# A change to a kernel

A Trainium2 kernel in raw Bass. Each change is traced through the code before it is run; then its result is given, and at the end why.

## The inputs

From the reference program:

~~~python
kernel_name = 'mk_adaln_d2_jaxref_r8_ef5b47'
~~~

The reference program's inputs, by name, type and shape:

~~~text
L0_attn_x: float32 [4, 512, 128]
L0_attn_W_q: float32 [128, 128]
L0_attn_W_dkv: float32 [128, 32]
L0_attn_W_uk: float32 [32, 128]
L0_attn_W_uv: float32 [32, 128]
L0_attn_W_o: float32 [128, 128]
L0_attn_ln_gamma: float32 [32]
L0_attn_ln_beta: float32 [32]
L0_ffn_Wr: float32 [128, 8]
L0_ffn_br: float32 [8]
L0_ffn_W1: float32 [8, 128, 256]
L0_ffn_b1: float32 [8, 256]
L0_ffn_W2: float32 [8, 256, 128]
L0_ffn_b2: float32 [8, 128]
L0_c: float32 [4, 128]
L0_wmod: float32 [128, 768]
L1_attn_w_attn: float32 [384, 128]
L1_attn_b_attn: float32 [384]
L1_attn_la_attn: float32 [32, 128]
L1_attn_lb_attn: float32 [384, 32]
L1_attn_w_proj: float32 [128, 128]
L1_attn_b_proj: float32 [128]
L1_attn_la_proj: float32 [32, 128]
L1_attn_lb_proj: float32 [128, 32]
L1_ffn_Wr: float32 [128, 8]
L1_ffn_W1: float32 [8, 128, 512]
L1_ffn_b1: float32 [8, 512]
L1_ffn_W2: float32 [8, 512, 128]
L1_ffn_b2: float32 [8, 128]
L1_c: float32 [4, 128]
L1_wmod: float32 [128, 768]
~~~

## The kernel

This version passes the check below. Parts that the changes do not touch are left out, as marked.

~~~python
from contextlib import ExitStack
import numpy as np
import concourse.bass as bass
from concourse import mybir
ALU = mybir.AluOpType
ACT = mybir.ActivationFunctionType
AX = mybir.AxisListType.X
F32 = mybir.dt.float32
BF16 = mybir.dt.bfloat16
U32 = mybir.dt.uint32
LAYERS = 2
B, T, C = 4, 512, 128
P = 128
NI = T // P
NT = B * NI
NH, HD = 16, 8
GH = 4
NG = NH // GH
STEPS = B * NG
LAT = 32
RANK = 32
NE = 8
FC = (2, 4)
CAPACITY = int(T / NE * 1.25)
EPS = 1e-5
SCALE = 1.0 / float(np.sqrt(HD))
FAR = 1e4
MASKED = -1e30
VW = HD + 1
VROW = NH * VW + 32 - VW
Q_PARTS = (0, 1, 0, 1, 0, 2)
K_PARTS = (0, 1, 1, 0, 2, 0)
MAX_ROW = HD * len(Q_PARTS)
HALF = 64
P_SLOTS = 20
W_SLOTS = 4
ST_UNITS = 10
PAIR_UNITS = (((0, 0, 0),), ((0, 1, 0), (0, 3, 384)), ((1, 0, 0),), ((1, 1, 0), (1, 3, 384)),
              ((0, 2, 0), (1, 2, 256)))
def build(nc, a, out):
    with ExitStack() as ctx:
        def sb(name, shape, dt=F32):
            return ctx.enter_context(nc.sbuf_tensor(name, shape, dt))
        def sem(name):
            return ctx.enter_context(nc.semaphore(name))
# ... lines 46 to 49 left out
        ident = sb("ident", [P, P])
# ... lines 51 to 53 left out
        before = sb("before", [P, P], BF16)
# ... lines 55 to 58 left out
        cosT = sb("cosT", [P, T])
        sinT = sb("sinT", [P, T])
        cT = sb("cT", [P, LAYERS * B])
        silu = sb("silu", [P, 3, LAYERS * B])
        modT = sb("modT", [P, LAYERS, 6, B])
# ... lines 64 to 110 left out
        wmod = pw[:, 0:3, :].rearrange("p a (b n) -> p (a b n)", b=1).rearrange("p (l n) -> p l n", l=LAYERS)
        silu_bc = pw[:, 3:5, :].rearrange("p a (m n) -> p (a m) n", n=P)
# ... lines 113 to 137 left out
        NS = NE * CAPACITY
# ... lines 139 to 145 left out
        bank = [ctx.enter_context(nc.psum_tensor(f"bank{i}", [P, 512], F32)) for i in range(3)]
        pair = [ctx.enter_context(nc.psum_tensor(f"pair{i}", [P, 2, 512], F32)) for i in range(2)]
        pvb = ctx.enter_context(nc.psum_tensor("pvb", [P, 512], F32))
        scr_q = nc.dram_tensor("scr_q", (B, NH, HALF, T), BF16, kind="Internal").ap()
        scr_k = nc.dram_tensor("scr_k", (B, NH, HALF, T), BF16, kind="Internal").ap()
        scr_m = nc.dram_tensor("scr_m", (B, NG, 48, P), BF16, kind="Internal").ap()
        ld_x = [sem(f"ld_x{b}") for b in range(B)]
        ld_small, ld_mod, ld_attn, ld_moe = sem("ld_small"), sem("ld_mod"), sem("ld_attn"), sem("ld_moe")
        ld_latent = sem("ld_latent")
        ld_exp = [sem(f"ld_exp{k}") for k in range(W_SLOTS)]
        tails, pool_init = sem("tails"), sem("pool_init")
        act_silu, dve_silu, setup = sem("act_silu"), sem("dve_silu"), sem("setup")
        swapped, factors, updated = sem("swapped"), sem("factors"), sem("updated")
        pair_full = sem("pair_full")
        bank_full = sem("bank_full")
# ... lines 161 to 164 left out
        rotated, biased, split, v_ready = sem("rotated"), sem("biased"), [sem(f"split_{n}") for n in "qk"], sem("v_ready")
# ... lines 166 to 178 left out
        summed, stored = sem("summed"), sem("stored")
        REDUCTIONS = (1, 3, 4, 6, 7)
        SMALL = ["cT", "ident", "identb", "mask_q", "mask_k", "before", "ones", "tail_q", "tail_k", "cosT", "sinT",
                 "iota8", "iota_s"]
        smalls = dict(ident=ident, identb=identb, mask_q=mask_q, mask_k=mask_k, before=before, ones=ones,
                      tail_q=tail_q, tail_k=tail_k, cosT=cosT, sinT=sinT, cT=cT, iota8=iota8, iota_s=iota_s)
        n_mod = 16 * (2 + LAYERS)
        n_small = 16 * (len(SMALL) - 2)
        wq_in = a["L0_attn_W_q"]
        attn_loads = [
            (wq[:, 0, :], wq_in), (wuk[:, 0, :], a["L0_attn_W_uk"]), (wuv[:], a["L0_attn_W_uv"]),
            (wdkv[:], a["L0_attn_W_dkv"]), (lnlat[:], a["lnlat"]), (wqkv[:], a["w_attnT"]),
            (la_attn[:], a["L1_attn_la_attn"]), (lb_attn[:], a["lb_attnT"]), (la_proj[:], a["L1_attn_la_proj"]),
# ... lines 192 to 200 left out
        w1_1 = w1[:].rearrange("p (e n) -> p e n", e=W_SLOTS)
        w2_1 = w2[:].rearrange("p (e k n) -> p e k n", e=W_SLOTS, k=FC[1])
        block = ctx.enter_context(nc.Block())
        @block.sync
        def _(sp):
            xv = a["L0_attn_x"].rearrange("b (i p) c -> b p i c", p=P)
            for n in SMALL[:2]:
                sp.dma_start(smalls[n][:], a[n]).then_inc(ld_mod, 16)
            for L in range(LAYERS):
                sp.dma_start(wmod[:, L, :], a[f"L{L}_wmod"]).then_inc(ld_mod, 16)
            for b in range(B):
                sp.dma_start(x[:, b * NI:(b + 1) * NI, :], xv[b]).then_inc(ld_x[b], 16)
            for dst, src in attn_loads[:5]:
                sp.dma_start(dst, src).then_inc(ld_latent, 16)
            for n in SMALL[2:]:
                sp.dma_start(smalls[n][:], a[n]).then_inc(ld_small, 16)
            for dst, src in attn_loads[5:]:
                sp.dma_start(dst, src).then_inc(ld_attn, 16)
            sp.wait_ge(ld_small, n_small)
            for b in range(B):
                for tile_, scr in ((tail_q, scr_q), (tail_k, scr_k)):
                    for h0 in (0, NH // 2):
                        sp.dma_start(scr[b, h0:h0 + NH // 2, MAX_ROW:HALF, :], tile_[:]).then_inc(tails, 16)
            sp.dma_start(w1_0, a["L0_ffn_W1"].rearrange("e p n -> p e n")).then_inc(ld_moe, 16)
            for e in range(NE):
                sp.dma_start(w2_0[:, e], a["L0_ffn_W2"][e].rearrange("(k p) n -> p k n", p=P)).then_inc(ld_moe, 16)
            def load_expert(e):
                k = e % W_SLOTS
                if e >= W_SLOTS:
                    sp.wait_ge(y_split, 5 * (e - W_SLOTS + 1))
                sp.dma_start(w1_1[:, k, :], a["L1_ffn_W1"][e]).then_inc(ld_exp[k], 16)
                sp.dma_start(w2_1[:, k], a["L1_ffn_W2"][e].rearrange("(k p) n -> p k n", p=P))\
                  .then_inc(ld_exp[k], 16)
            def write_parts(L, b):
                for n, (scr, order_) in enumerate(((scr_q, Q_PARTS), (scr_k, K_PARTS))):
                    sp.wait_ge(split[n], 4 * (L * B + b + 1))
                    for r, part in enumerate(order_):
                        sp.dma_start(scr[b, :, r * HD:(r + 1) * HD, :], parts[:, n, part, :])\
                          .then_inc(scr_done[n][b], 16)
            def load_operands(L, b):
                sp.wait_ge(scr_done[0][b], 96 * (L + 1))
                sp.wait_ge(scr_done[1][b], 96 * (L + 1))
                for g in range(NG):
# ... lines 244 to 277 left out
        def _(pool):
            nc.gpsimd.memset(negh[:], -0.5).then_inc(pool_init, 1)
            nc.gpsimd.memset(kop[:, 0, :, :], 0.0).then_inc(pool_init, 1)
            nc.gpsimd.memset(kop[:, 1, :, :], 0.0).then_inc(pool_init, 1)
            nc.gpsimd.memset(vaug[:], 1.0).then_inc(pool_init, 1)
            nc.gpsimd.memset(onesf[:], 1.0).then_inc(pool_init, 1)
            pool.wait_ge(pool_init, 5)
            def stat(L, half, b):
                n = (2 * L + half) * B + b
                pool.wait_ge(ln_mv, NI * (n + 1))
                nc.gpsimd.tensor_scalar(ve[:, b, :], mv[:, b, :, 1], EPS, None, ALU.add).then_inc(ln_ve, 1)
                pool.wait_ge(ln_ve, n + 1)
                nc.gpsimd.tensor_tensor(rstd[:, b, :], ve[:, b, :], negh[:], ALU.pow).then_inc(ln_rstd, 1)
            def lat(b):
                pool.wait_ge(lat_mv, NI * (b + 1))
                nc.gpsimd.tensor_scalar(lve[:], lmv[:, :, 1], EPS, None, ALU.add).then_inc(lat_ve, 1)
                pool.wait_ge(lat_ve, b + 1)
                nc.gpsimd.tensor_tensor(lrstd[:], lve[:], negh[:], ALU.pow).then_inc(lat_rstd, 1)
            def max_turn(L, s):
                b, g = divmod(s, NG)
                gs = L * STEPS + s
                pool.wait_ge(m_copied, gs + 1)
                pool.dma_start(scr_m[b, g], mT[:, s % 2, :]).then_inc(m_out[g], 16)
                pool.wait_ge(m_out[g], 16 * (L * B + b + 1))
                src = scr_m[b, g].rearrange("(r part k) q -> r part k q", r=2, part=3)
                for par in range(2):
                    row = par * HALF + MAX_ROW
                    pool.dma_start(qop[row:row + 3, b % 2, 2 * g:2 * g + 2, :].rearrange("p j (i q) -> p (j i) q", i=NI),
                                   src[par]).then_inc(m_in[g], 16)
            work = dict(stat=stat, lat=lat, max_turn=max_turn)
            for name, *at in ORDER:
                if name in work:
                    work[name](*at)
        @block.scalar
        def _(act):
            nb = [0]
            def next_bank():
                nb[0] += 1
                act.wait_ge(bank_full, nb[0])
                return bank[(nb[0] - 1) % 3]
            def modulation():
                act.wait_ge(ld_mod, n_mod)
                nc.scalar.activation(silu[:, 0, :], cT[:], ACT.Exp, scale=-1.0).then_inc(act_silu, 1)
            def turn(L, half, b):
                src = next_bank()
                act.wait_ge(setup, 2)
                nc.scalar.activation(hT[:, b * T:(b + 1) * T], src[:], ACT.Identity,
                                     scale=modT[:, L, 3 * half + 1, b:b + 1],
                                     bias=modT[:, L, 3 * half, b:b + 1]).then_inc(h_ready, 1)
            def lat_turn(b):
                src = next_bank()
                act.wait_ge(ld_latent, n_latent)
                nc.scalar.activation(latT[:], src[0:LAT, :], ACT.Identity, scale=lnlat[:, 0:1],
                                     bias=lnlat[:, 1:2]).then_inc(latT_ready, 1)
            def bias_qk(b):
                for n in range(2):
                    src = next_bank()
                    act.wait_ge(split[n], 4 * (B + b))
                    nc.scalar.activation(full[:, n, :], src[:], ACT.Identity, bias=bqk[:, n:n + 1])\
                        .then_inc(biased, 1)
            def split_part(L, b, n, k):
# ... lines 339 to 341 left out
                if k == 0:
                    if L == 0:
                        act.wait_ge(rotated, 6 * b + 3 * n + 3)
                    else:
                        act.wait_ge(biased, 2 * b + n + 1)
                    if L * B + b:
                        act.wait_ge(scr_done[n][(b - 1) % B], 96 * (L + (b > 0)))
                    nc.scalar.activation(parts[:, n, 0, :], full[:, n, :], ACT.Copy).then_inc(split[n], 1)
                else:
                    act.wait_ge(split[n], base + 2)
                    nc.scalar.activation(parts[:, n, 1, :], rot[:, n, :], ACT.Copy).then_inc(split[n], 1)
            def scores_k(L, s, u):
                src = next_bank()
                gs = L * STEPS + s
                if u == 0 and gs >= 2:
                    act.wait_ge(pv_done, gs - 1)
                nc.scalar.activation(pw[:, (s % 2) * ST_UNITS + u, :], src[:], ACT.Exp, scale=SCALE)\
                    .then_inc(weights, 1)
            def max_turn(L, s):
                src = next_bank()
                gs = L * STEPS + s
                if gs >= 2:
                    gp = gs - 2
                    act.wait_ge(m_out[gp % NG], 16 * (gp // NG + 1))
                nc.scalar.activation(mT[:, s % 2, :], src[0:48, :].bitcast(BF16)[:, 0:P], ACT.Copy)\
                    .then_inc(m_copied, 1)
            def out_turn(L, b):
                src = next_bank()
                nc.scalar.activation(oT[:], src[:], ACT.Copy).then_inc(oT_ready, 1)
            def weigh_copy(L, s):
                gs = L * STEPS + s
                act.wait_ge(pv_done, gs + 1)
                if gs == 0:
                    act.wait_ge(factors, 4 * LAYERS)
                if gs >= 2:
                    act.wait_ge(o_step, 2 * (gs - 1))
                nc.scalar.activation(oT4[:, gs % 2, :], pvb[:], ACT.Copy).then_inc(pv_copied, 1)
            def route_exp(L, b):
                ts = slice(b * NI, (b + 1) * NI)
                act.wait_ge(exp_in, L * B + b + 1)
                if L == 0:
                    nc.scalar.activation(wk[:, 1, ts], wk[:, 0, ts], ACT.Exp).then_inc(exp_out, 1)
                else:
                    nc.scalar.activation(ex[:, ts, :], lgs[:, ts, :], ACT.Exp).then_inc(exp_out, 1)
            def hidden(n):
                if n == 0:
                    act.wait_ge(ld_attn, n_attn)
                b, e = divmod(n, NE)
                for f in range(FC[0]):
                    src = next_bank()
                    nc.scalar.activation(pw[:, (n % 3) * FC[0] + f, :], src[:], ACT.Relu,
                                         bias=b1[0][:, e, f:f + 1]).then_inc(hidden0, 1)
            def dispatch(b, k):
                src = next_bank()
                nc.scalar.activation(bufT[:, k * 4:(k + 1) * 4, b, :],
                                     src[:, 0:4 * CAPACITY].rearrange("p (e n) -> p e n", e=4), ACT.Identity,
                                     scale=modT[:, 1, 4, b:b + 1], bias=modT[:, 1, 3, b:b + 1])\
                    .then_inc(buf_ready, 1)
            def slots_turn(b, i):
                src = next_bank()
                nc.scalar.activation(slotsT[b][:, :, i * P:(i + 1) * P],
                                     src[0:CAPACITY, :].bitcast(BF16).rearrange("p (e n) -> p e n", e=NE),
                                     ACT.Copy).then_inc(slotsT_ready, 1)
            def expert_hidden(e):
                for f in range(FC[1]):
                    src = next_bank()
                    nc.scalar.activation(hid1[:, e % 2, f, :], src[:, 0:B * CAPACITY], ACT.Relu,
                                         bias=b1[1][:, e, f:f + 1]).then_inc(hidden1, 1)
            def expert_out(e):
                src = next_bank()
                nc.scalar.activation(oT4[:, e % 2, 0:B * CAPACITY], src[:, 0:B * CAPACITY], ACT.Identity,
                                     bias=b2_1[:, e:e + 1]).then_inc(yT_ready, 1)
            work = dict(modulation=modulation, turn=turn, lat_turn=lat_turn, scores_k=scores_k,
                        bias_qk=bias_qk, split_part=split_part, max_turn=max_turn, out_turn=out_turn, weigh_copy=weigh_copy, route_exp=route_exp, hidden=hidden, dispatch=dispatch,
                        slots_turn=slots_turn, expert_hidden=expert_hidden, expert_out=expert_out)
            for name, *at in ORDER:
                if name in work:
                    work[name](*at)
        @block.tensor
        def _(pe):
# ... lines 422 to 424 left out
            def next_pair(*reader):
                n = np_[0] % 2
                np_[0] += 1
                if pair_read[n]:
                    pe.wait_ge(*pair_read[n])
                pair_read[n] = reader
                return pair[n]
            def next_bank(*reader):
                n = nb[0] % 3
                nb[0] += 1
                if bank_read[n]:
                    pe.wait_ge(*bank_read[n])
                bank_read[n] = reader
                return bank[n]
            def modulation():
                pe.wait_ge(ld_mod, n_mod)
                pe.wait_ge(dve_silu, 4)
                u = next_pair(setup, 1)
                for L in range(LAYERS):
                    for j in range(6):
                        last = mm(u[:, 0, L * 24 + j * B:L * 24 + (j + 1) * B], wmod[:, L, j * C:(j + 1) * C],
                                  silu[:, 2, L * B:(L + 1) * B], start=True, stop=True)
                last.then_inc(pair_full, 1)
            def gate_factors(L):
                u = next_pair(factors, 4 * L + 4)
                gw = wmod[:, L, :].rearrange("p (j k c) -> p k j c", j=2, k=3)[:, 2]
                for b in range(B):
                    last = mm(u[:, b // 2, (b % 2) * 256:(b % 2 + 1) * 256], silu_bc[:, L * B + b, :], gw,
                              start=True, stop=True)
                last.then_inc(pair_full, 1)
            def low_rank():
                pe.wait_ge(ld_attn, n_attn)
                u = next_pair(updated, 2)
                mm(u[:, 0, 0:3 * C], la_attn[:], lb_attn[:], start=True, stop=True)
                mm(u[:, 1, 0:C], la_proj[:], lb_proj[:], start=True, stop=True).then_inc(pair_full, 1)
            def turn(L, half, b):
                n = (2 * L + half) * B + b
                if n == 0:
                    pe.wait_ge(ld_small, n_small)
                dst = next_bank(h_ready, n + 1)
                pe.wait_ge(ln_xn, NI * (n + 1))
                for i in range(NI):
                    last = nc.tensor.transpose(dst[:, i * P:(i + 1) * P], xn[:, b * NI + i, :], ident[:])
                last.then_inc(bank_full, 1)
            def lat(b):
                if b == 0:
                    pe.wait_ge(ld_latent, n_latent)
                    pe.wait_ge(swapped, 4)
                u = next_pair(lat_copied, b + 1)
# ... lines 474 to 478 left out
            def rotate_q(b):
                u = next_pair(rotated, 6 * b + 2)
                for v in range(2):
                    last = mm(u[:, v, :], wq[:, v, :], hT[:, b * T:(b + 1) * T], start=True, stop=True)
                last.then_inc(pair_full, 1)
            def lat_turn(b):
                dst = next_bank(latT_ready, b + 1)
                pe.wait_ge(latn_ready, NI * (b + 1))
                for i in range(NI):
                    last = nc.tensor.transpose(dst[0:LAT, i * P:(i + 1) * P], latn[:, i, :], ident[:])
                last.then_inc(bank_full, 1)
            def rotate_k(b):
                u = next_pair(rotated, 6 * b + 5)
                pe.wait_ge(latT_ready, b + 1)
                for v in range(2):
                    last = mm(u[:, v, :], wuk[:, v, :], latT[:], start=True, stop=True)
                last.then_inc(pair_full, 1)
            def bias_qk(b):
                if b == 0:
                    pe.wait_ge(updated, 2)
                pe.wait_ge(h_ready, 2 * B + b + 1)
                for v in range(2):
                    dst = next_bank(biased, 2 * b + v + 1)
                    mm(dst[:], wqkv[:, v * C:(v + 1) * C], hT[:, b * T:(b + 1) * T],
                       start=True, stop=True).then_inc(bank_full, 1)
            def values(L, b):
                u = next_pair(v_ready, NI * (L * B + b + 1))
# ... lines 506 to 509 left out
                    else:
                        last = mm(dst, hT[:, b * T + i * P:b * T + (i + 1) * P], wqkv[:, 2 * C:3 * C],
                                  start=True, stop=True)
                last.then_inc(pair_full, 1)
            def scores_q(L, s, k):
                b, g = divmod(s, NG)
                if k == 0:
                    pe.wait_ge(op_loaded[b % 2][g], 64 * (L * 2 + b // 2 + 1))
                u = next_pair(reduced, 7 * (L * STEPS + s) + REDUCTIONS[k])
                if k < 4:
                    pr, tiles = k // 2, ((3, 0),) if k % 2 == 0 else ((2, 0), (0, 384))
                    jobs = [(2 * pr + v, v, i, c0) for v in range(2) for i, c0 in tiles]
                else:
                    jobs = [(h, h // 2, 1, (h % 2) * 256) for h in range(GH)]
                for h, v, i, c0 in jobs:
                    head = g * GH + h
                    n = (i + 1) * P
                    mm(u[:, v, c0:c0 + n], qop[:, b % 2, head // 2, i * P:(i + 1) * P],
                       kop[:, b % 2, head, 0:n], start=True, stop=False)
                    last = mm(u[:, v, c0 + i * P:c0 + n], identb[:], mask_q[:], start=False, stop=True)
                last.then_inc(pair_full, 1)
            def max_turn(L, s):
                dst = next_bank(m_copied, L * STEPS + s + 1)
                pe.wait_ge(msplit, 4 * (L * STEPS + s + 1))
                tb = dst[0:48, :].bitcast(BF16)[:, 0:P]
                nc.tensor.transpose(tb, mparts[:, s % 2].rearrange("p a b c -> p (a b c)"), identb[:])\
                    .then_inc(bank_full, 1)
            def scores_k(L, s, k):
                b, g = divmod(s, NG)
                if k == 0:
# ... lines 540 to 569 left out
            def normalise(L, s):
                gs = L * STEPS + s
                u = next_pair(o_step, 2 * (gs + 1))
                pe.wait_ge(pv_copied, gs + 1)
                for i in range(NI):
                    last = nc.tensor.transpose(u[:, 0, i * P:(i + 1) * P], oT4[:, gs % 2, i * P:(i + 1) * P],
                                               ident[:])
                last.then_inc(pair_full, 1)
            def out_turn(L, b):
                dst = next_bank(oT_ready, L * B + b + 1)
                pe.wait_ge(o_step, 2 * (L * STEPS + (b + 1) * NG))
                for i in range(NI):
                    last = nc.tensor.transpose(dst[:, i * P:(i + 1) * P], o_nat[:, b % 2, i, :], ident[:])
                last.then_inc(bank_full, 1)
            def project(L, b):
                u = next_pair(gated, 2 * L * B + b + 1)
                pe.wait_ge(oT_ready, L * B + b + 1)
                for i in range(NI):
                    dst = u[:, 0, i * C:(i + 1) * C]
                    last = mm(dst, oT[:, i * P:(i + 1) * P], wo[:, L, :], start=True, stop=(L == 0))
                    if L == 1:
                        last = mm(dst, onesf[:], bproj[:], start=False, stop=True)
                last.then_inc(pair_full, 1)
            def logits(L, b):
                if L * B + b == 0:
                    pe.wait_ge(ld_attn, n_attn)
                u = next_pair(logits_read, L * B + b + 1)
                pe.wait_ge(h_ready, (2 * L + 1) * B + b + 1)
                for i in range(NI):
                    last = mm(u[:, 0, i * NE:(i + 1) * NE], hT[:, b * T + i * P:b * T + (i + 1) * P], wr[:, L, :],
                              start=True, stop=True)
                last.then_inc(pair_full, 1)
            def gate_turn(b):
                u = next_pair(gT_ready, b + 1)
                pe.wait_ge(gate_ready, b + 1)
                for i in range(NI):
                    last = nc.tensor.transpose(u[0:NE, 0, i * P:(i + 1) * P], gate[:, b * NI + i, :], ident[:])
                last.then_inc(pair_full, 1)
            def acc_start(b):
                u = next_pair(acc_started, b + 1)
                pe.wait_ge(gT_ready, b + 1)
                for i in range(NI):
                    last = mm(u[:, 0, i * C:(i + 1) * C], gT[:, i * P:(i + 1) * P], b2_0[:], start=True, stop=True)
                last.then_inc(pair_full, 1)
# ... lines 614 to 622 left out
            def hidden(n):
                if n == 0:
                    pe.wait_ge(ld_moe, 16 * (NE + 1))
                b, e = divmod(n, NE)
                for f in range(FC[0]):
                    dst = next_bank(hidden0, FC[0] * n + f + 1)
                    mm(dst[:], w1_0[:, e, f * P:(f + 1) * P], hT[:, b * T:(b + 1) * T],
                       start=True, stop=True).then_inc(bank_full, 1)
# ... lines 631 to 649 left out
            def slots_turn(b, i):
                dst = next_bank(slotsT_ready, NI * b + i + 1)
                tb = dst[0:CAPACITY, :].bitcast(BF16)
                for e in range(NE):
                    last = nc.tensor.transpose(tb[:, e * P:(e + 1) * P], slots[b % 2][:, i, e, :], identb[:])
                last.then_inc(bank_full, 1)
            def slot_weights(b):
                u = next_pair(slot_w_ready, b + 1)
                pe.wait_ge(gsplit, 4 * (b + 1))
                for e in range(NE):
                    for i in range(NI):
                        last = mm(u[0:CAPACITY, 0, 3 * e:3 * e + 3], slots[b % 2][:, i, e, :],
                                  gparts[:, b * NI + i, e, :], start=(i == 0), stop=(i == NI - 1))
                last.then_inc(pair_full, 1)
            def expert_hidden(e):
                pe.wait_ge(ld_exp[e % W_SLOTS], 32 * (e // W_SLOTS + 1))
                if e == 0:
                    pe.wait_ge(buf_ready, 2 * B)
                for f in range(FC[1]):
                    dst = next_bank(hidden1, FC[1] * e + f + 1)
                    mm(dst[:, 0:B * CAPACITY], w1_1[:, e % W_SLOTS, f * P:(f + 1) * P],
                       bufT[:, e].rearrange("p b n -> p (b n)"), start=True, stop=True).then_inc(bank_full, 1)
            def expert_out(e):
                dst = next_bank(yT_ready, e + 1)
                pe.wait_ge(hidden1, FC[1] * (e + 1))
                for f in range(FC[1]):
                    last = mm(dst[:, 0:B * CAPACITY], w2_1[:, e % W_SLOTS, f, :], hid1[:, e % 2, f, :],
                              start=(f == 0), stop=(f == FC[1] - 1))
                last.then_inc(bank_full, 1)
# ... lines 679 to 714 left out
        def _(v):
            V = nc.vector
            npair = [0]
            def next_pair():
                n = npair[0]
                npair[0] += 1
                v.wait_ge(pair_full, n + 1)
                return pair[n % 2]
            def tiles_of(b):
                return slice(b * NI, (b + 1) * NI)
            def modulation():
                v.wait_ge(act_silu, 1)
                V.tensor_scalar(silu[:, 1, :], silu[:, 0, :], 1.0, None, ALU.add).then_inc(dve_silu, 1)
                v.wait_ge(dve_silu, 1)
                V.reciprocal(silu[:, 0, :], silu[:, 1, :]).then_inc(dve_silu, 1)
                v.wait_ge(dve_silu, 2)
                V.tensor_tensor(silu[:, 2, :], cT[:], silu[:, 0, :], ALU.mult).then_inc(dve_silu, 1)
                v.wait_ge(dve_silu, 3)
                V.tensor_copy(silu_bc[:], silu[:, 2, :].unsqueeze(2).to_broadcast([P, LAYERS * B, P]))\
                    .then_inc(dve_silu, 1)
                u = next_pair()
                V.tensor_copy(modT[:], u[:, 0, 0:48].rearrange("p (l j b) -> p l j b", l=LAYERS, j=6))\
                    .then_inc(setup, 1)
                v.wait_ge(setup, 1)
                V.tensor_scalar(modT[:, :, 1::3, :], modT[:, :, 1::3, :], 1.0, None, ALU.add).then_inc(setup, 1)
            def swap_halves():
                v.wait_ge(ld_latent, n_latent)
                for w in (wq, wuk):
                    wv = w[:].rearrange("p v (h s k) -> p v h s k", s=2, k=HD // 2)
                    for s_ in range(2):
                        V.tensor_copy(wv[:, 1, :, s_, :], wv[:, 0, :, 1 - s_, :]).then_inc(swapped, 1)
            def gate_factors(L):
                u = next_pair()
                uv = u[:].rearrange("p a (b j c) -> p (a b) j c", b=2, j=2)
                if L:
                    v.wait_ge(factors, 4 * L)
                V.tensor_scalar(gsign, uv, 0.0, 2.0, ALU.is_ge, ALU.mult).then_inc(factors, 1)
                v.wait_ge(factors, 4 * L + 1)
                V.scalar_tensor_tensor(out=gabs, in0=gsign, scalar=-1.0, in1=uv,
                                       op0=ALU.add, op1=ALU.mult).then_inc(factors, 1)
                v.wait_ge(factors, 4 * L + 2)
                V.tensor_scalar(gabs, gabs, 0.25, None, ALU.max).then_inc(factors, 1)
                v.wait_ge(factors, 4 * L + 3)
                V.scalar_tensor_tensor(out=gates[:, L * B:(L + 1) * B], in0=gsign, scalar=-1.0,
                                       in1=gabs, op0=ALU.add, op1=ALU.mult).then_inc(factors, 1)
            def low_rank():
                u = next_pair()
                v.wait_ge(ld_attn, n_attn)
                V.scalar_tensor_tensor(out=wqkv[:], in0=u[:, 0, 0:3 * C], scalar=0.5, in1=wqkv[:],
                                       op0=ALU.mult, op1=ALU.add).then_inc(updated, 1)
                V.scalar_tensor_tensor(out=wo[:, 1, :], in0=u[:, 1, 0:C], scalar=0.5, in1=wo[:, 1, :],
                                       op0=ALU.mult, op1=ALU.add).then_inc(updated, 1)
            def stat(L, half, b):
                n = (2 * L + half) * B + b
                if n < B:
# ... lines 770 to 778 left out
            def norm(L, half, b):
                n = (2 * L + half) * B + b
                v.wait_ge(ln_mv, NI * (n + 1))
                v.wait_ge(ln_rstd, n + 1)
                for i in range(NI):
                    t = b * NI + i
                    V.tensor_scalar(xn[:, t, :], x[:, t, :], mv[:, b, i, 0:1], rstd[:, b, i:i + 1],
                                    ALU.subtract, ALU.mult).then_inc(ln_xn, 1)
# ... lines 787 to 798 left out
            def lat_norm(b):
                v.wait_ge(lat_mv, NI * (b + 1))
                v.wait_ge(lat_rstd, b + 1)
                if b:
                    v.wait_ge(latT_ready, b)
                for i in range(NI):
                    V.tensor_scalar(latn[:, i, :], latc[:, i, :], lmv[:, i, 0:1], lrstd[:, i:i + 1],
                                    ALU.subtract, ALU.mult).then_inc(latn_ready, 1)
            def split_part(L, b, n, k):
                if k % 2 == 0:
                    return
                base = 4 * (L * B + b)
                v.wait_ge(split[n], base + k)
                if k == 1:
                    V.tensor_tensor(rot[:, n, :], full[:, n, :], parts[:, n, 0, :], ALU.subtract).then_inc(split[n], 1)
# ... lines 814 to 816 left out
            def rotate(b, n):
                u = next_pair()
                done = 6 * b + 3 * n
                if b or n:
                    v.wait_ge(split[0], 4 * (b + n))
                if b:
                    v.wait_ge(split[1], 4 * b)
                V.tensor_tensor(rot[:, 0, :], u[:, 0, :], cosT[:], ALU.mult).then_inc(rotated, 1)
                V.tensor_tensor(rot[:, 1, :], u[:, 1, :], sinT[:], ALU.mult).then_inc(rotated, 1)
                v.wait_ge(rotated, done + 2)
                V.tensor_tensor(full[:, n, :], rot[:, 0, :], rot[:, 1, :], ALU.add).then_inc(rotated, 1)
            def rotate_q(b):
                rotate(b, 0)
            def rotate_k(b):
                rotate(b, 1)
            def values(L, b):
# ... lines 833 to 837 left out
                for i in range(NI):
                    if L == 0:
                        V.tensor_copy(dst[:, i], src[:, i]).then_inc(v_ready, 1)
                    else:
                        V.tensor_tensor(dst[:, i], src[:, i], bv[:].rearrange("p (h k) -> p h k", k=HD), ALU.add)\
                            .then_inc(v_ready, 1)
            def scores_q(L, s, k):
                u = next_pair()
                gs = L * STEPS + s
                nm = negmax[:, s % 2]
                if k == 0 and gs >= 2:
                    v.wait_ge(msplit, 4 * (gs - 1))
                pr = k // 2
                if k == 4:
                    V.tensor_reduce(nm[:, :, :, 1], u[:].rearrange("p j (r n) -> p r j n", r=2), AX, ALU.max,
                                    negate=True).then_inc(reduced, 1)
                    split_max(gs)
                elif k % 2 == 0:
                    V.tensor_reduce(nm[:, :, pr, 3], u[:], AX, ALU.max, negate=True).then_inc(reduced, 1)
                else:
                    V.tensor_reduce(nm[:, :, pr, 2], u[:, :, 0:384], AX, ALU.max, negate=True)\
                        .then_inc(reduced, 1)
                    V.tensor_reduce(nm[:, :, pr, 0], u[:, :, 384:512], AX, ALU.max, negate=True)\
                        .then_inc(reduced, 1)
# ... lines 862 to 883 left out
            def residual(src, L, half, b):
                n = (2 * L + half) * B + b + 1
                gb = gates[:, L * B + b, half, :].unsqueeze(1).to_broadcast([P, NI, C])
                if n == 1:
                    v.wait_ge(factors, 4 * LAYERS)
                else:
                    v.wait_ge(x_done, n - 1)
                V.tensor_tensor(upd[:], src, gb, ALU.mult).then_inc(gated, 1)
                v.wait_ge(gated, n)
                xb = x[:, tiles_of(b), :]
                V.tensor_tensor(xb, xb, upd[:], ALU.add).then_inc(x_done, 1)
            def project(L, b):
                residual(next_pair()[:, 0, :].rearrange("p (i c) -> p i c", i=NI), L, 0, b)
# ... lines 897 to 915 left out
            def r(ins):
                nroute[0] += 1
                ins.then_inc(route_step, 1)
                v.wait_ge(route_step, nroute[0])
            def bc(col):
                return col.unsqueeze(2).to_broadcast([P, NI, NE])
# ... lines 922 to 955 left out
            def gate_turn(b):
                u = next_pair()
                if b:
                    v.wait_ge(acc_started, b)
                V.tensor_copy(gT[:], u[0:NE, 0, :]).then_inc(gT_ready, 1)
            def acc_start(b):
                u = next_pair()
                V.tensor_copy(acc[:, tiles_of(b), :], u[:, 0, :].rearrange("p (t c) -> p t c", t=NI))\
                    .then_inc(acc_started, 1)
            def position(b):
                u = next_pair()
                v.wait_ge(chosen, 2 * (b + 1))
                V.tensor_tensor(pos[:, tiles_of(b)], u[:, 0, 0:NI * NE].rearrange("p (t e) -> p t e", e=NE),
                                away[:, tiles_of(b)], ALU.add).then_inc(pos_ready, 1)
# ... lines 970 to 982 left out
            def gate_residual(b):
                v.wait_ge(acc_step, NI * NE * (b + 1))
                residual(acc[:, tiles_of(b), :], 0, 1, b)
# ... lines 986 to 1025 left out
            def slot_weights(b):
                u = next_pair()
                V.tensor_reduce(slot_w[0:CAPACITY, :, b], u[0:CAPACITY, 0, 0:3 * NE].rearrange("p (e k) -> p e k", e=NE),
                                AX, ALU.add).then_inc(slot_w_ready, 1)
            def expert_turn(e):
                v.wait_ge(y_turned, e + 1)
# ... lines 1032 to 1046 left out
                V.tensor_copy(dst[:, 1, :], res).then_inc(y_split, 1)
                v.wait_ge(y_split, 5 * e + 4)
                V.tensor_tensor(dst[:, 2, :], res, dst[:, 1, :], ALU.subtract).then_inc(y_split, 1)
            def finish(b):
                v.wait_ge(summed, b + 1)
                residual(pair[b // 2][:, b % 2, :].rearrange("p (i c) -> p i c", i=NI), 1, 1, b)
            work = dict(modulation=modulation, swap_halves=swap_halves, gate_factors=gate_factors,
                        low_rank=low_rank, stat=stat, norm=norm, lat=lat, rotate_q=rotate_q, lat_norm=lat_norm,
                        rotate_k=rotate_k, split_part=split_part, values=values, scores_q=scores_q, normalise=normalise,
                        project=project, logits=logits, route=route,
                        gate_turn=gate_turn, acc_start=acc_start, position=position, outputs=outputs,
                        gate_residual=gate_residual, split_gates=split_gates, split_rows=split_rows,
                        fill_slots=fill_slots, slot_weights=slot_weights, expert_turn=expert_turn, finish=finish)
            for name, *at in ORDER:
                if name in work:
                    work[name](*at)
def with_extras(base, extras):
    out, k = [], 0
    for n, stage in enumerate(base):
        out.append(stage)
        upto = len(extras) * (n + 1) // len(base)
        out += extras[k:upto]
        k = upto
    return out
def norm_stages(L, half, b):
    return [("stat", L, half, b), ("norm", L, half, b), ("turn", L, half, b)]
def split_stages(L, b, n):
    return [("split_part", L, b, n, k) for k in range(4)]
def input_stages(L, b):
    if L == 0:
        return [("lat", b), ("rotate_q", b), ("lat_norm", b)] + split_stages(L, b, 0) + \
               [("lat_turn", b), ("rotate_k", b)] + split_stages(L, b, 1) + [("values", L, b)]
    queries, keys = split_stages(L, b, 0), split_stages(L, b, 1)
    return [("bias_qk", b)] + [stage for two in zip(queries, keys) for stage in two] + [("values", L, b)]
def routing_stages(L, b):
    out = norm_stages(L, 1, b) + [("logits", L, b), ("route_exp", L, b), ("route", L, b)]
    return out + ([("gate_turn", b), ("acc_start", b)] if L == 0 else [("position", b)])
def attention_step(L, s, extras):
    base = []
    later = {0: 0, 2: 1, 4: 2, 6: 3, 8: 4}
    for u in range(ST_UNITS):
        base.append(("scores_k", L, s, u))
        if u in later and s + NG < STEPS:
            base.append(("scores_q", L, s + NG, later[u]))
        if u == 3 and s + NG - 1 < STEPS:
            base.append(("max_turn", L, s + NG - 1))
        if s and u == 3:
            base.append(("weigh", L, s - 1))
        if s and u == 4:
            base.append(("weigh_copy", L, s - 1))
        if s and u == 7:
            base.append(("normalise", L, s - 1))
    return with_extras(base, extras)
def first_scores(L):
    out = []
    for s in range(NG):
        out += [("scores_q", L, s, k) for k in range(5)]
        if s:
            out.append(("max_turn", L, s - 1))
    return out
def attention_stages(L, more):
    out = []
    pending = []
    for s in range(STEPS):
        extras = list(more.get(s, []))
        b, r = divmod(s, NG)
        if b:
            done = routing_stages(L, b - 1)
            extras += {0: [], 1: [("out_turn", L, b - 1)], 2: [("project", L, b - 1)] + done[:1],
                       3: done[1:4]}[r]
        if r == 0 and b > 1:
            extras = routing_stages(L, b - 2)[4:] + extras
        out += attention_step(L, s, extras)
    return out
def tail_stages(L):
    last = routing_stages(L, B - 1)
    return ([("weigh", L, STEPS - 1), ("weigh_copy", L, STEPS - 1)],
            routing_stages(L, B - 2)[4:] + [("normalise", L, STEPS - 1), ("out_turn", L, B - 1),
                                            ("project", L, B - 1)] + last)
def order():
    out = [("modulation",)]
    n = [norm_stages(0, 0, b) for b in range(B)]
    out += n[0][:1] + n[1][:1] + n[0][1:] + [("swap_halves",)] + input_stages(0, 0) + n[1][1:] + n[2][:1] + input_stages(0, 1)
    out += with_extras(first_scores(0), n[3][:1] + n[2][1:] + n[3][1:] +
                        [("gate_factors", 0), ("gate_factors", 1), ("low_rank",)])
    out += attention_stages(0, {0: input_stages(0, 2)[:7], 1: input_stages(0, 2)[7:],
                                4: input_stages(0, 3)[:7], 5: input_stages(0, 3)[7:]})
    now, tail = tail_stages(0)
    out += now
    groups = []
    for b in range(B):
        for e in range(NE):
            nth = b * NE + e
            if nth == 0:
                groups.append([("hidden", 0)])
            groups.append(([("hidden", nth + 1)] if nth + 1 < B * NE else []) + [("outputs", nth)])
    flat = groups[0]
    g = groups[1:]
    later = [[("gate_residual", b)] + norm_stages(1, 0, b) + input_stages(1, b) for b in range(B)]
    flat += sum(with_extras(g[0:NE], [[t] for t in tail]), [])
    flat += sum(with_extras(g[NE:2 * NE], [[t] for t in later[0]]), [])
    first = first_scores(1)
    cut = len(first) // 2
    flat += sum(with_extras(g[2 * NE:3 * NE], [[t] for t in later[1] + first[:cut]]), [])
    flat += sum(with_extras(g[3 * NE:], [[t] for t in later[2] + first[cut:]]), [])
    out += flat
    out += attention_stages(1, {0: later[3][:5], 1: later[3][5:10], 2: later[3][10:]})
    now, tail = tail_stages(1)
    def dispatch(b):
        return [("split_gates", b), ("split_rows", b), ("fill_slots", b), ("dispatch", b, 0), ("dispatch", b, 1)] + \
               [("slots_turn", b, i) for i in range(NI)] + [("slot_weights", b)]
    out += with_extras(now + dispatch(0) + dispatch(1), tail[:-len(routing_stages(1, B - 1)) + 3])
    out += with_extras(dispatch(2), tail[-len(routing_stages(1, B - 1)) + 3:])
    out += dispatch(3)
    out += [("expert_hidden", 0), ("expert_out", 0), ("expert_hidden", 1)]
    for e in range(NE):
        out.append(("expert_turn", e))
        if e + 1 < NE:
            out.append(("expert_out", e + 1))
        if e + 2 < NE:
            out.append(("expert_hidden", e + 2))
        out.append(("combine", e))
    return out + [("finish", b) for b in range(B)]
ORDER = order()
def kernel(**inputs):
# ... lines 1172 to 1190 left out
    for L in range(LAYERS):
        arrays[f"b1_{L}"] = ins[f"L{L}_ffn_b1"].reshape(NE, FC[L], P).transpose(2, 0, 1)
    arrays["b2_1"] = ins["L1_ffn_b2"].T
    row, col = np.arange(P)[:, None], np.arange(P)[None, :]
# ... lines 1195 to 1204 left out
    half = HD // 2
# ... lines 1206 to 1208 left out
    arrays["cosT"] = np.tile(cos, (C // half, 1)).astype(f32)
    arrays["sinT"] = np.tile(np.concatenate([-sin, sin]), (NH, 1)).astype(f32)
    nc = bacc.Bacc("TRN2", target_bir_lowering=False, num_devices=1)
    arrays = {k: np.ascontiguousarray(x) for k, x in arrays.items()}
    aps = {k: nc.dram_tensor(f"in_{k}", x.shape, mybir.dt.from_np(x.dtype), kind="ExternalInput").ap()
           for k, x in arrays.items()}
    out = nc.dram_tensor("out_0", (B, T, C), F32, kind="ExternalOutput").ap()
# ... lines 1216 to 1219 left out
~~~

## The check

Each version is built for the chip and then run in the instruction-level simulator with its race detector on. The run must end, and the outputs must be finite and agree with the reference within bounds. A version can fail by a data race, a semaphore race, a deadlock, NaN or inf, wrong values, a read of memory that it has not written, or a refusal by the build. The simulator fills memory that was never written with NaN and refuses most reads of bytes that still belong to an earlier tile.

## Change 1, to the kernel above

~~~diff
--- before.py
+++ after.py
@@ -151,7 +151,7 @@
         scr_m = nc.dram_tensor("scr_m", (B, NG, 48, P), BF16, kind="Internal").ap()
         ld_x = [sem(f"ld_x{b}") for b in range(B)]
         ld_small, ld_mod, ld_attn, ld_moe = sem("ld_small"), sem("ld_mod"), sem("ld_attn"), sem("ld_moe")
-        ld_latent = sem("ld_latent")
+        ld_latent, ld_c, copied = sem("ld_latent"), sem("ld_c"), sem("copied")
         ld_exp = [sem(f"ld_exp{k}") for k in range(W_SLOTS)]
         tails, pool_init = sem("tails"), sem("pool_init")
         act_silu, dve_silu, setup = sem("act_silu"), sem("dve_silu"), sem("setup")
@@ -182,7 +182,9 @@
                  "iota8", "iota_s"]
         smalls = dict(ident=ident, identb=identb, mask_q=mask_q, mask_k=mask_k, before=before, ones=ones,
                       tail_q=tail_q, tail_k=tail_k, cosT=cosT, sinT=sinT, cT=cT, iota8=iota8, iota_s=iota_s)
-        n_mod = 16 * (2 + LAYERS)
+        n_mod = 16 * (1 + LAYERS)
+        FIRST_MOD = [(0, 0), (0, 1)]
+        OTHER_MOD = [(L, j) for L in range(LAYERS) for j in range(6) if (L, j) not in FIRST_MOD]
         n_small = 16 * (len(SMALL) - 2)
         wq_in = a["L0_attn_W_q"]
         attn_loads = [
@@ -204,11 +206,12 @@
         @block.sync
         def _(sp):
             xv = a["L0_attn_x"].rearrange("b (i p) c -> b p i c", p=P)
-            for n in SMALL[:2]:
-                sp.dma_start(smalls[n][:], a[n]).then_inc(ld_mod, 16)
+            sp.dma_start(cT[:], a["cT"]).then_inc(ld_c, 16)
+            sp.dma_start(x[:, 0:NI, :], xv[0]).then_inc(ld_x[0], 16)
+            sp.dma_start(ident[:], a["ident"]).then_inc(ld_mod, 16)
             for L in range(LAYERS):
                 sp.dma_start(wmod[:, L, :], a[f"L{L}_wmod"]).then_inc(ld_mod, 16)
-            for b in range(B):
+            for b in range(1, B):
                 sp.dma_start(x[:, b * NI:(b + 1) * NI, :], xv[b]).then_inc(ld_x[b], 16)
             for dst, src in attn_loads[:5]:
                 sp.dma_start(dst, src).then_inc(ld_latent, 16)
@@ -315,12 +318,15 @@
                 nb[0] += 1
                 act.wait_ge(bank_full, nb[0])
                 return bank[(nb[0] - 1) % 3]
-            def modulation():
-                act.wait_ge(ld_mod, n_mod)
+            def silus():
+                act.wait_ge(ld_c, 16)
                 nc.scalar.activation(silu[:, 0, :], cT[:], ACT.Exp, scale=-1.0).then_inc(act_silu, 1)
             def turn(L, half, b):
                 src = next_bank()
-                act.wait_ge(setup, 2)
+                if L == half == b == 0:
+                    act.wait_ge(setup, 1)
+                elif L == b == 0:
+                    act.wait_ge(setup, 3)
                 nc.scalar.activation(hT[:, b * T:(b + 1) * T], src[:], ACT.Identity,
                                      scale=modT[:, L, 3 * half + 1, b:b + 1],
                                      bias=modT[:, L, 3 * half, b:b + 1]).then_inc(h_ready, 1)
@@ -411,7 +417,7 @@
                 src = next_bank()
                 nc.scalar.activation(oT4[:, e % 2, 0:B * CAPACITY], src[:, 0:B * CAPACITY], ACT.Identity,
                                      bias=b2_1[:, e:e + 1]).then_inc(yT_ready, 1)
-            work = dict(modulation=modulation, turn=turn, lat_turn=lat_turn, scores_k=scores_k,
+            work = dict(silus=silus, turn=turn, lat_turn=lat_turn, scores_k=scores_k,
                         bias_qk=bias_qk, split_part=split_part, max_turn=max_turn, out_turn=out_turn, weigh_copy=weigh_copy, route_exp=route_exp, hidden=hidden, dispatch=dispatch,
                         slots_turn=slots_turn, expert_hidden=expert_hidden, expert_out=expert_out)
             for name, *at in ORDER:
@@ -436,17 +442,19 @@
                     pe.wait_ge(*bank_read[n])
                 bank_read[n] = reader
                 return bank[n]
-            def modulation():
-                pe.wait_ge(ld_mod, n_mod)
-                pe.wait_ge(dve_silu, 4)
-                u = next_pair(setup, 1)
-                for L in range(LAYERS):
-                    for j in range(6):
-                        last = mm(u[:, 0, L * 24 + j * B:L * 24 + (j + 1) * B], wmod[:, L, j * C:(j + 1) * C],
-                                  silu[:, 2, L * B:(L + 1) * B], start=True, stop=True)
+            def modulation(which):
+                if which == 0:
+                    pe.wait_ge(ld_mod, n_mod)
+                    pe.wait_ge(dve_silu, 3)
+                u = next_pair(setup, 2 * which + 1)
+                for L, j in FIRST_MOD if which == 0 else OTHER_MOD:
+                    col = (6 * L + j) * B
+                    last = mm(u[:, 0, col:col + B], wmod[:, L, j * C:(j + 1) * C], silu[:, 2, L * B:(L + 1) * B],
+                              start=True, stop=True)
                 last.then_inc(pair_full, 1)
             def gate_factors(L):
                 u = next_pair(factors, 4 * L + 4)
+                pe.wait_ge(dve_silu, 4)
                 gw = wmod[:, L, :].rearrange("p (j k c) -> p k j c", j=2, k=3)[:, 2]
                 for b in range(B):
                     last = mm(u[:, b // 2, (b % 2) * 256:(b % 2 + 1) * 256], silu_bc[:, L * B + b, :], gw,
@@ -459,8 +467,6 @@
                 mm(u[:, 1, 0:C], la_proj[:], lb_proj[:], start=True, stop=True).then_inc(pair_full, 1)
             def turn(L, half, b):
                 n = (2 * L + half) * B + b
-                if n == 0:
-                    pe.wait_ge(ld_small, n_small)
                 dst = next_bank(h_ready, n + 1)
                 pe.wait_ge(ln_xn, NI * (n + 1))
                 for i in range(NI):
@@ -513,6 +519,8 @@
                 last.then_inc(pair_full, 1)
             def scores_q(L, s, k):
                 b, g = divmod(s, NG)
+                if L == s == k == 0:
+                    pe.wait_ge(ld_small, n_small)
                 if k == 0:
                     pe.wait_ge(op_loaded[b % 2][g], 64 * (L * 2 + b // 2 + 1))
                 u = next_pair(reduced, 7 * (L * STEPS + s) + REDUCTIONS[k])
@@ -722,21 +730,28 @@
                 return pair[n % 2]
             def tiles_of(b):
                 return slice(b * NI, (b + 1) * NI)
-            def modulation():
+            def silus():
                 v.wait_ge(act_silu, 1)
                 V.tensor_scalar(silu[:, 1, :], silu[:, 0, :], 1.0, None, ALU.add).then_inc(dve_silu, 1)
                 v.wait_ge(dve_silu, 1)
                 V.reciprocal(silu[:, 0, :], silu[:, 1, :]).then_inc(dve_silu, 1)
                 v.wait_ge(dve_silu, 2)
                 V.tensor_tensor(silu[:, 2, :], cT[:], silu[:, 0, :], ALU.mult).then_inc(dve_silu, 1)
-                v.wait_ge(dve_silu, 3)
-                V.tensor_copy(silu_bc[:], silu[:, 2, :].unsqueeze(2).to_broadcast([P, LAYERS * B, P]))\
-                    .then_inc(dve_silu, 1)
-                u = next_pair()
-                V.tensor_copy(modT[:], u[:, 0, 0:48].rearrange("p (l j b) -> p l j b", l=LAYERS, j=6))\
-                    .then_inc(setup, 1)
-                v.wait_ge(setup, 1)
-                V.tensor_scalar(modT[:, :, 1::3, :], modT[:, :, 1::3, :], 1.0, None, ALU.add).then_inc(setup, 1)
+            def modulation(which):
+                u = next_pair()
+                for L, j0, j1 in ((0, 0, 2),) if which == 0 else ((0, 2, 6), (1, 0, 6)):
+                    V.tensor_copy(modT[:, L, j0:j1, :],
+                                  u[:, 0, (6 * L + j0) * B:(6 * L + j1) * B].rearrange("p (j b) -> p j b", b=B))\
+                        .then_inc(copied, 1)
+                if which == 0:
+                    v.wait_ge(copied, 1)
+                    V.tensor_scalar(modT[:, 0, 1, :], modT[:, 0, 1, :], 1.0, None, ALU.add).then_inc(setup, 1)
+                    V.tensor_copy(silu_bc[:], silu[:, 2, :].unsqueeze(2).to_broadcast([P, LAYERS * B, P]))\
+                        .then_inc(dve_silu, 1)
+                else:
+                    v.wait_ge(copied, 3)
+                    V.tensor_scalar(modT[:, 0, 4, :], modT[:, 0, 4, :], 1.0, None, ALU.add).then_inc(setup, 1)
+                    V.tensor_scalar(modT[:, 1, 1::3, :], modT[:, 1, 1::3, :], 1.0, None, ALU.add).then_inc(setup, 1)
             def swap_halves():
                 v.wait_ge(ld_latent, n_latent)
                 for w in (wq, wuk):
@@ -1050,7 +1065,7 @@
             def finish(b):
                 v.wait_ge(summed, b + 1)
                 residual(pair[b // 2][:, b % 2, :].rearrange("p (i c) -> p i c", i=NI), 1, 1, b)
-            work = dict(modulation=modulation, swap_halves=swap_halves, gate_factors=gate_factors,
+            work = dict(silus=silus, modulation=modulation, swap_halves=swap_halves, gate_factors=gate_factors,
                         low_rank=low_rank, stat=stat, norm=norm, lat=lat, rotate_q=rotate_q, lat_norm=lat_norm,
                         rotate_k=rotate_k, split_part=split_part, values=values, scores_q=scores_q, normalise=normalise,
                         project=project, logits=logits, route=route,
@@ -1081,15 +1096,16 @@
 def routing_stages(L, b):
     out = norm_stages(L, 1, b) + [("logits", L, b), ("route_exp", L, b), ("route", L, b)]
     return out + ([("gate_turn", b), ("acc_start", b)] if L == 0 else [("position", b)])
+LEAD = 4
 def attention_step(L, s, extras):
     base = []
     later = {0: 0, 2: 1, 4: 2, 6: 3, 8: 4}
     for u in range(ST_UNITS):
         base.append(("scores_k", L, s, u))
-        if u in later and s + NG < STEPS:
-            base.append(("scores_q", L, s + NG, later[u]))
-        if u == 3 and s + NG - 1 < STEPS:
-            base.append(("max_turn", L, s + NG - 1))
+        if u in later and s + LEAD < STEPS:
+            base.append(("scores_q", L, s + LEAD, later[u]))
+        if u == 3 and s + LEAD - 1 < STEPS:
+            base.append(("max_turn", L, s + LEAD - 1))
         if s and u == 3:
             base.append(("weigh", L, s - 1))
         if s and u == 4:
@@ -1099,7 +1115,7 @@
     return with_extras(base, extras)
 def first_scores(L):
     out = []
-    for s in range(NG):
+    for s in range(LEAD):
         out += [("scores_q", L, s, k) for k in range(5)]
         if s:
             out.append(("max_turn", L, s - 1))
@@ -1124,9 +1140,10 @@
             routing_stages(L, B - 2)[4:] + [("normalise", L, STEPS - 1), ("out_turn", L, B - 1),
                                             ("project", L, B - 1)] + last)
 def order():
-    out = [("modulation",)]
     n = [norm_stages(0, 0, b) for b in range(B)]
-    out += n[0][:1] + n[1][:1] + n[0][1:] + [("swap_halves",)] + input_stages(0, 0) + n[1][1:] + n[2][:1] + input_stages(0, 1)
+    out = [("silus",)] + n[0][:1] + [("modulation", 0)] + n[0][1:] + [("swap_halves",)]
+    one, two = input_stages(0, 0), input_stages(0, 1)
+    out += one[:2] + n[1][:1] + [one[2]] + one[3:7] + n[1][1:] + one[7:9] + [("modulation", 1)] + one[9:] + two[:2] + n[2][:1] + two[2:]
     out += with_extras(first_scores(0), n[3][:1] + n[2][1:] + n[3][1:] +
                         [("gate_factors", 0), ("gate_factors", 1), ("low_rank",)])
     out += attention_stages(0, {0: input_stages(0, 2)[:7], 1: input_stages(0, 2)[7:],
~~~

### Trace

1. The hunks, in order.
 - New semaphores `ld_c` and `copied`.
 - `n_mod` falls from 64 to 48; `FIRST_MOD` has 2 (L, j) pairs, `OTHER_MOD` 10.
 - SP: `cT` counts on `ld_c`, `x` batch 0 goes early, `ident` stays on `ld_mod`, and the `x` loop starts at 1.
 - ACT: `silus` waits `ld_c`; `turn` waits `setup` 1 or 3.
 - PE: `modulation(which)` uses two pair tiles; `gate_factors` waits `dve_silu` 4; the `ld_small` wait leaves `turn` and enters `scores_q`.
 - DVE: `silus` is cut out of `modulation`; `modT` is copied in pieces on `copied`; `silu_bc` is written in part 0.
 - `LEAD = 4` replaces `NG` in three places; `order()` is rearranged.

2. Load counts. `ld_mod` now receives `ident` and two `wmod` slices, 3 × 16 = 48, equal to `16 * (1 + LAYERS)`. `ld_c` receives a single 16 and ACT waits for 16. `ld_x[0]` still gets one increment. Each wait asks for the full total, so the Trainium skill's DMA warning about partial sums of in-flight DMAs does not bite here.

3. Does DVE read `cT` unguarded in `silus`? It waits `act_silu` 1, raised by the ACT instruction after `act.wait_ge(ld_c, 16)`; that chain orders it. DVE steps wait `dve_silu` 1 and 2 between dependent operations. PE waits `dve_silu` 3 before reading `silu[:, 2, :]`. Closed.

4. `silu_bc`. Its copy raises `dve_silu` to 4. It reads `silu[:, 2, :]`, whose increment to 3 was seen by PE before `pair_full`, on which DVE's `next_pair` in `modulation(0)` waits. So DVE's own read after write is ordered through PE. `gate_factors` waits for 4. It lies in `pw[:, 3:5]`, apart from `wmod` in `pw[:, 0:3]`. Closed.

5. `modT` and `setup`. Part 0 copies columns 0..8 into `modT[:, 0, 0:2]`, `copied` = 1, waits 1, adds 1.0 to j=1, `setup` = 1. Part 1 copies `(0,2..5)` and `(1,0..5)`: columns 8..24 and 24..48, `copied` = 3, waits 3, then two adds, to `modT[:, 0, 4]` and to `modT[:, 1, 1]` and `[:, 1, 4]`, `setup` = 3. ACT `turn(0,0,0)` waits 1 and uses j=0,1 only. `turn(0,1,0)` waits 3 before j=3,4; layer 1 turns come later on ACT. Later b with half 0 need only the first part. In-place adds are disjoint. Closed.

6. Pair reuse. `next_pair(setup, 2 * which + 1)` gives (setup,1) and (setup,3). The reads of `u` are the copies; `setup` 1 comes after `copied` 1 was waited for, `setup` 3 after `copied` 3. The tile is thus released only after its readers ended. `modulation(1)` stands after `rotate_k` in one `ORDER` shared by PE and DVE, so tile numbers agree. Part 1's matmuls read `wmod`, which PE awaited in part 0.

7. Can the new order deadlock? The first stages are silus, stat(0), modulation(0), norm(0), turn(0), swap_halves, lat(0), rotate_q(0), stat(1), lat_norm(0), four splits, norm(1), turn(1), lat_turn(0), rotate_k(0), modulation(1), four splits, values. Pool meets stat(0), lat(0), stat(1); DVE's lat(0) precedes its stat(1), the same order. The bank sequence turn(0), turn(1), lat_turn(0) is the same on PE and ACT. Splits pass between ACT and DVE with no stage of a later number needed. No cycle is seen; `lat` and `stat` are partly left out.

8. `LEAD = 4` equals `NG = NH // GH = 16 // 4 = 4`, so those hunks change nothing.

9. The removed block in PE `turn`: `pe.wait_ge(ld_small, n_small)` at n = 0. `turn` itself needs `ident`, now covered by `ld_mod` 48, awaited in `modulation(0)` earlier on PE. But what else did that wait cover? `ld_small` counts `SMALL[2:]`: identb, the masks, before, ones, tails, `cosT`, `sinT`, iotas. PE's `identb` and `mask_q` first appear in `scores_q(0,0,0)`, where the wait now stands.

10. `cosT` and `sinT` are read by DVE in `rotate`:
 `V.tensor_tensor(rot[:, 0, :], u[:, 0, :], cosT[:], ALU.mult)`.
 Its printed waits for b=0, n=0 are only `next_pair()`, i.e. `pair_full`; the `split` waits are skipped as `b or n` is false. Formerly `pair_full` from `rotate_q(0)` came after PE had waited `ld_small` in `turn(0,0,0)`, which ordered the load. Now PE reaches `scores_q(0,0,0)` only in `first_scores(0)`, after input_stages(0,0) and (0,1), so four `rotate` calls run before any PE wait on `ld_small`.

11. Does another semaphore close it? PE `lat(0)` waits `ld_latent`, `swapped`; ACT waits `ld_c`, `setup`, `bank_full`. SP issues the five latent loads before the smalls, so `ld_latent` says nothing about `cosT`. SP's own `ld_small` wait guards the tails; the score operands depend on those, but only after `rotate`. Lines of DVE `stat` and `lat` and PE `lat` are left out and are not guessed at. On the printed lines the DMA write of `cosT` and `sinT` and the DVE reads of them have nothing between them.

12. Which failure is met first? Whether the bytes have landed depends on timing: if not, it is a read of unwritten memory; if so, the values are right. The missing order exists on every schedule, and the race detector is on. Other smalls, such as `iota8`, serve later stages that follow `scores_q`.

13. Weighing: loads, `modT`, pairs and order hold up; the lost cover on `cosT`/`sinT` is a missing edge on every run. The forecast is a data race in SBUF between the SP load and the DVE read in `rotate`, with a read of unwritten memory as the next likely report.

Verdict before the run: it fails with a data race (chance of passing: 7 in 100).

### Result

The version failed with a data race.

~~~text
RaceCondition: Single-core race (core 0)
READ(cosT) without proper synchronization with prior op WRITE(cosT) that updates ld_small to 128, but this READ only waited on ld_small >= 0. The prior op is SDMA packets on HWDGE queue of SP (qSPDynamicHW) engines 0,1,2,3,4,5,6,7,8,9,10,11,12,13,14,15 (#20 on engine 0).
Prior Instruction I-72 :  SP DMACopy out=[dt.float32@cosT_set:[[512, 128], [1, 512]]] in=[dt.float32@in_cosT_set:[[512, 128], [1, 512]]] queue=qSPDynamicHW mode=Copy oob_is_err=True cce_op=AluOpType.bypass single_packet=False ant_dge_precooked=True  update:S[ld_small]+=16
Current Instruction I-7430 : DVE TensorTensor wait:S[pair_full]>=3 out=[dt.float32@rot_set:[[1024, 128], [1, 512]]] in=[dt.float32@pair0_set:[[1024, 128], [1, 512]], dt.float32@cosT_set:[[512, 128], [1, 512]]] op=AluOpType.mult  update:S[rotated]++1
~~~

## Trying a fix

Steps 9 and 10 found this. The `READ(cosT)` of I-7430 is the first DVE multiply in `rotate(0, 0)`, waiting only `pair_full` 3; the writer, I-72, brings `ld_small` to 128. DVE needs its own wait for all of `n_small`, which also covers `sinT`.

~~~diff
--- before.py
+++ after.py
@@ -835,4 +835,6 @@
                 if b or n:
                     v.wait_ge(split[0], 4 * (b + n))
+                else:
+                    v.wait_ge(ld_small, n_small)
                 if b:
                     v.wait_ge(split[1], 4 * b)
~~~

The first `rotate` now waits for every load counted on `ld_small`, so `cosT` and `sinT` have landed, and later DVE reads of the small tables follow in program order. SP issues those loads without waiting for any compute, so no cycle arises. PE keeps its wait in `scores_q`. What remains is a second fault in the rearranged stages, mainly in left-out lines of `stat`, `lat` or `combine`; the printed counts agree, so passing is likely. Chance of passing: 88 in 100.

The patched version passed the check.

The pass confirms that DVE's own wait closes the missing order on `cosT` and `sinT`, and that the rearranged stages, whose left-out lines the forecast could not weigh, end with right values; the patched version was not run on a chip. The patch cures the fault and keeps the change. It also orders the first rotation after the other small loads, such as `iota8`, because they share `ld_small`. No hunk was tested alone.

## Why change 1 failed

The rule that decides the case comes from the Trainium skill's DMA page: only the full completion count says that a load has landed. Before the change, PE's `ld_small` wait in `turn(0, 0, 0)` stood in front of `rotate_q(0)`, whose `pair_full` increment passed that order on to DVE. On a chip, the values could be wrong whenever DVE read before the tables arrived.

The trace in hindsight. Steps 9 and 10 decided it: they listed what the removed PE wait had covered and followed `cosT` to a DVE read with no other wait.

Step 12's claim that `iota8` serves only stages after `scores_q` rests on left-out lines. Step 7's freedom from deadlock rested partly on the left-out `lat` and `stat`; the patched version keeps that stage arrangement, and it ran to its end. Step 12's early read of unwritten memory was not run.

To carry over. When a wait is moved later on one engine, list every buffer its semaphore covers and check the other engines that relied on it through a later semaphore, not only the moving engine's own operands.
